# A change to a kernel

A Trainium2 kernel in Tile for eight cores. Each change is traced through the code before it is run; then its result is given, and at the end why.

## The inputs

From the reference program:

~~~python
kernel_name = 'mk_adj_preln_d2_adj_64_eb52b3'
_drawn_inputs = setup_float32
def setup_float32(seed: int = 0):
    np.random.seed(seed)
    _w = jnp.asarray
    def _rec_inputs():
        import jax
        import jax.numpy as jnp
        _gk = jax.random.key(0)
        x = -0.006082 + 1.001 * jax.random.normal(jax.random.fold_in(_gk, 1), (128, 128, 64), jnp.float32)
        _a = jax.random.bernoulli(jax.random.fold_in(_gk, 2), 0.0625, (128, 128, 128))
        _a = jnp.logical_or(_a, jnp.swapaxes(_a, -1, -2))
        _a = jnp.logical_or(_a, jnp.eye(128, dtype=bool))
        _af = _a.astype(jnp.float32)
        _af = _af * jax.random.uniform(jax.random.fold_in(_gk, 3), (128, 128, 128), jnp.float32, 0.05, 4.42607)
        adj = _af
        return x, adj
    x, adj = _rec_inputs()
    def _L0_gnn_setup():
        import jax, jax.numpy as jnp
        import numpy as np
        key = jax.random.key(0)
        ks = jax.random.split(key, 6)
        B, N, F, H, O = (2, 512, 64, 192, 64)
        x = jax.random.normal(ks[0], (B, N, F), dtype=jnp.float32)
        adj = jax.random.normal(ks[1], (B, N, N), dtype=jnp.float32)
        W1 = jax.random.normal(ks[2], (2 * F, H), dtype=jnp.float32) * (1.0 / np.sqrt(2 * F))
        b1 = jax.random.normal(ks[3], (H,), dtype=jnp.float32) * 0.02
        W2 = jax.random.normal(ks[4], (H, O), dtype=jnp.float32) * (1.0 / np.sqrt(H))
        b2 = jax.random.normal(ks[5], (O,), dtype=jnp.float32) * 0.02
        return {'x': x, 'adj': adj, 'W1': W1, 'b1': b1, 'W2': W2, 'b2': b2}
    _L0_gnn_all = _L0_gnn_setup()
    _L0_gnn_in = {k: v for k, v in _L0_gnn_all.items() if k in ('W1', 'b1', 'W2', 'b2', )}
    del _L0_gnn_all
    def _L1_gnn_setup():
        import jax, jax.numpy as jnp
        import numpy as np
        B, N, F_IN, F_OUT = (32, 2048, 64, 64)
        key = jax.random.key(0)
        k1, k2, k3 = jax.random.split(key, 3)
        vertices = jax.random.normal(k1, (B, N, F_IN), dtype=jnp.float32)
        g_mat = jax.random.uniform(k2, (B, N, N), dtype=jnp.float32)
        W = jax.random.normal(k3, (F_OUT, F_IN), dtype=jnp.float32) * (1.0 / np.sqrt(F_IN))
        return {'vertices': vertices, 'g_mat': g_mat, 'W': W}
    _L1_gnn_all = _L1_gnn_setup()
    _L1_gnn_in = {k: v for k, v in _L1_gnn_all.items() if k in ('W', )}
    del _L1_gnn_all
    return {
        "x": x,
        "adj": adj,
        "L0_gnn_W1": _L0_gnn_in["W1"],
        "L0_gnn_b1": _L0_gnn_in["b1"],
        "L0_gnn_W2": _L0_gnn_in["W2"],
        "L0_gnn_b2": _L0_gnn_in["b2"],
        "L1_gnn_W": _L1_gnn_in["W"],
    }
def setup_float32(seed=0):
    import zlib
    import numpy as np
    out = dict(_drawn_inputs(seed))
    spreads = {}
    factors = {}
    for name, (base, spread) in spreads.items():
        noise = np.random.default_rng([zlib.crc32(name.encode()), seed]).standard_normal(out[name].shape)
        drawn = base * np.exp(spread * noise) if base else spread * noise
        out[name] = jnp.asarray(drawn.astype(out[name].dtype))
    for name, factor in factors.items():
        out[name] = (out[name] * factor).astype(out[name].dtype)
    return out
def setup_inputs():
    return {k: jnp.asarray(v).astype(jnp.bfloat16) for k, v in setup_float32(0).items()}
~~~

## The kernel

This version passes the check below.

~~~python
from contextlib import ExitStack
import concourse.bass as bass
from concourse import mybir
from concourse.masks import make_identity, make_upper_triangular
BF = mybir.dt.bfloat16
F32 = mybir.dt.float32
ALU = mybir.AluOpType
ACTF = mybir.ActivationFunctionType
ENG = mybir.EngineType
NG = 16
NP = 8
F = 64
H = 192
T0 = 19
EB = 128
NON = 512.0
GROUPS = [[0], [1, 2], [3, 4], [5, 6], [7]]
SLOTG = [[0], [1, 2], [3, 4], [5, 6, 7]]
POOLT = ()
LAG = 3
FBP = 3
XH = T0 // 2
CHUNKS = ["A0", "B0", "A1", "B1", "XA", "XB", "L"]
def input_shard_spec():
    s = ("core_a", "core_b", "hbm")
    return {"x": (s, None, None), "adj": (s, None, None)}
def kernel(tc, ins, outs):
    nc = tc.nc
    x, adj, out = ins["x"], ins["adj"], outs[0]
    w1, b1, w2, b2, wl1 = (ins[k] for k in ("L0_gnn_W1", "L0_gnn_b1", "L0_gnn_W2", "L0_gnn_b2", "L1_gnn_W"))
    mm = nc.tensor.matmul
    kw = dict(skip_group_check=True)
    act = nc.scalar.activation
    dve, pool = nc.vector, nc.gpsimd
    with ExitStack() as es:
        cst = es.enter_context(tc.sbuf_pool(name="cst", bufs=1))
        wk = es.enter_context(tc.sbuf_pool(name="wk", bufs=2))
        wk3 = es.enter_context(tc.sbuf_pool(name="wk3", bufs=3))
        ev = es.enter_context(tc.sbuf_pool(name="ev", bufs=4))
        pg = es.enter_context(tc.psum_pool(name="pg", bufs=2))
        pa = es.enter_context(tc.psum_pool(name="pa", bufs=2))
        pm = es.enter_context(tc.psum_pool(name="pm", bufs=2))
        A = cst.tile([128, NG, 128], BF, name="A")
        X = cst.tile([128, NG, F], BF, name="X")
        W1 = cst.tile([128, 2, H], BF, name="W1")
        W2t = cst.tile([128, F], BF, name="W2t")
        W2bd = cst.tile([128, 128], BF, name="W2bd")
        Wn = cst.tile([128, 128], BF, name="Wn")
        b2r = cst.tile([128, 2, F], BF, name="b2r")
        b2p = cst.tile([128, 2, F], BF, name="b2p")
        b1b = cst.tile([128, 448], BF, name="b1b")
        h2s = [cst.tile([128, 192], BF, name=f"h2_{k}") for k in range(2)]
        b1T = cst.tile([128, 256], BF, name="b1T")
        W2x = cst.tile([128, F], BF, name="W2x")
        RC = cst.tile([128, 448], BF, name="RC")
        RN = cst.tile([128, 448], BF, name="RN")
        LP = cst.tile([128, 512], BF, name="LP")
        b1r = cst.tile([128, H], BF, name="b1r")
        VC = cst.tile([128, 128], BF, name="VC")
        ident = cst.tile([128, 128], BF, name="ident")
        tri = cst.tile([128, 128], BF, name="tri")
        stri = cst.tile([128, 128], BF, name="stri")
        trb = cst.tile([128, 128], BF, name="trb")
        iot = cst.tile([128, EB], F32, name="iot")
        iob = cst.tile([128, EB], F32, name="iob")
        o128 = cst.tile([128, 128], BF, name="o128")
        zero = cst.tile([128, 1], F32, name="zero")
        warm = cst.tile([128, 1], F32, name="warm")
        mhalf = cst.tile([128, NG], F32, name="mhalf")
        m128 = cst.tile([128, 128], BF, name="m128")
        one = cst.tile([128, 1], BF, name="one")
        S1 = cst.tile([128, H], BF, name="S1")
        W1bT = cst.tile([128, 256], BF, name="W1bT")
        WTbd = cst.tile([128, 128], BF, name="WTbd")
        XR = cst.tile([128, NG, F], F32, name="XR")
        adjT = cst.tile([128, NG * 128], BF, name="adjT")
        RK = cst.tile([128, NG * 128], BF, name="RK")
        mk = cst.tile([128, NG * 128], BF, name="mk")
        mvx = cst.tile([128, NG, 2], F32, name="mvx")
        rsx = cst.tile([128, NG], F32, name="rsx")
        mks = cst.tile([128, NG * 128], BF, name="mks")
        ne = cst.tile([128, NG], F32, name="ne")
        offs = cst.tile([128, 2, NG], F32, name="offs")
        offb = cst.tile([128, NG], BF, name="offb")
        E8 = [cst.tile([128, 8, 2, F], BF, name=f"E8_{p}") for p in range(NP)]
        def adj_load(eng, a, b):
            eng.dma_start(out=A[:, a:b, :], in_=adj[a:b].rearrange("g j k -> j g k"))
        def x_load(eng, a, b):
            eng.dma_start(out=X[:, a:b, :], in_=x[a:b].rearrange("g j f -> j g f"))
        def gcols(g, n=1):
            return slice(g * 128, (g + n) * 128)
        def layernorm_stats(xin, n, tag):
            st = wk.tile([128, n, 6], F32, name=f"st{tag}")
            mv = wk.tile([128, n, 2], F32, name=f"mv{tag}")
            for g in range(n):
                dve.bn_stats(out=st[:, g, :], in_=xin[:, g, :])
            for g in range(n):
                dve.bn_aggr(out=mv[:, g, :], in_=st[:, g, :])
            rs = wk.tile([128, n], F32, name=f"rs{tag}")
            pool.tensor_scalar(rs[:], mv[:, :, 1], 1e-5, None, op0=ALU.add)
            pool.tensor_tensor(rs[:], rs[:], mhalf[:, 0:n], op=ALU.pow)
            return mv, rs
        def ranks(grp):
            g0, n = 2 * grp[0], 2 * len(grp)
            c = gcols(g0, n)
            yield "P"
            pt = pm.tile([128, n * 128], BF, name="pt", tag="mp")
            for g in range(n):
                nc.tensor.transpose(pt[:, gcols(g)], A[:, g0 + g, :], ident[:])
            yield "E"
            act(adjT[:, c], pt[:], ACTF.Copy)
            yield "E"
            dve.tensor_scalar(mk[:, c], adjT[:, c], 0.0, None, op0=ALU.is_gt)
            yield "P"
            pr = pm.tile([128, n * 128], F32, name="pr", tag="mp")
            mm(pr[:], lhsT=trb[:], rhs=mk[:, c], start=True, stop=True)
            yield "E"
            act(RK[:, c], pr[:], ACTF.Copy, bias=NON)
            yield "E"
            dve.tensor_scalar(mks[:, c], RK[:, c], float(T0), None, op0=ALU.is_lt)
        def degrees(g0, n):
            yield "P"
            pd = pm.tile([128, n], F32, name="pd", tag="mp")
            for g in range(n):
                mm(pd[:, g : g + 1], lhsT=mk[:, gcols(g0 + g)], rhs=one[:], start=(g == 0), stop=True, **kw)
            yield "E"
            dve.tensor_scalar(ne[:, g0 : g0 + n], pd[:], float(T0), float(-T0), op0=ALU.min, op1=ALU.add)
            ov = wk.tile([128, n], BF, name="ov")
            dve.tensor_scalar(ov[:], pd[:], float(-T0), 0.0, op0=ALU.add, op1=ALU.max)
            yield "P"
            pf = pm.tile([128, 2, n], F32, name="pf", tag="mp")
            mm(pf[:, 0, :], lhsT=stri[:], rhs=ov[:], start=True, stop=True, **kw)
            mm(pf[:, 1, :], lhsT=tri[:], rhs=ov[:], start=False, stop=True, **kw)
            yield "E"
            act(offs[:, :, g0 : g0 + n], pf[:], ACTF.Copy)
            pool.tensor_copy(offb[:, g0 : g0 + n], offs[:, 0, g0 : g0 + n])
        def overflow_edges(grp, lohi, lob, res, pfx="", RK=RK):
            g0, n = 2 * grp[0], 2 * len(grp)
            pl = cst if pfx else wk
            yield "P"
            pk = pm.tile([128, n * 128], BF, name="pk", tag="mp")
            for g in range(n):
                nc.tensor.transpose(pk[:, gcols(g)], RK[:, gcols(g0 + g)], ident[:])
            yield "E"
            rkN = pl.tile([128, n, 128], BF, name=pfx + "rkN")
            act(rkN[:].rearrange("p g k -> p (g k)"), pk[:], ACTF.Copy)
            jl = pl.tile([128, n, EB], BF, name=pfx + "jl")
            jh = pl.tile([128, n, EB], BF, name=pfx + "jh")
            J = pl.tile([128, n, EB], BF, name=pfx + "J")
            for g in range(n):
                for k, t in ((0, jl), (1, jh)):
                    pool.tensor_scalar(t[:, g, :], iot[:], lohi[:, k, g0 + g : g0 + g + 1], None, op0=ALU.is_ge)
                pool.tensor_tensor(J[:, g, :], jl[:, g, :], jh[:, g, :], op=ALU.subtract)
                yield "E"
            yield "E"
            yield "P"
            pj = pm.tile([128, n * 128], BF, name="pj", tag="mp")
            for g in range(n):
                nc.tensor.transpose(pj[:, gcols(g)], J[:, g, :], ident[:])
            yield "E"
            JT = pl.tile([128, n, 128], BF, name=pfx + "JT")
            act(JT[:].rearrange("p g j -> p (g j)"), pj[:], ACTF.Copy)
            yield "P"
            pq = pm.tile([128, n, EB], F32, name="pq", tag="mp")
            for g in range(n):
                mm(pq[:, g, :], lhsT=rkN[:, g, :], rhs=J[:, g, :], start=(g == 0), stop=False, **kw)
                mm(pq[:, g, :], lhsT=lob[:, g0 + g : g0 + g + 1].broadcast_to([128, 128]), rhs=J[:, g, :], start=False, stop=True, **kw)
            yield "E"
            K = pl.tile([128, n, EB], BF, name=pfx + "K")
            dve.tensor_tensor(K[:], pq[:], iob[:].unsqueeze(1).broadcast_to([128, n, EB]), op=ALU.is_equal)
            for i, p in enumerate(grp):
                res[p] = (J, JT, K, 2 * i)
        def moments(g0, n):
            yield "E"
            st = wk.tile([128, n, 6], F32, name="sta")
            for g in range(0, n, 4):
                if g:
                    yield "E"
                m = min(g + 4, n)
                for u in range(g, m):
                    dve.bn_stats(out=st[:, u, :], in_=X[:, g0 + u, :])
                for u in range(g, m):
                    dve.bn_aggr(out=mvx[:, g0 + u, :], in_=st[:, u, :])
            c = slice(g0, g0 + n)
            pool.tensor_scalar(rsx[:, c], mvx[:, c, 1], 1e-5, None, op0=ALU.add)
            pool.tensor_tensor(rsx[:, c], rsx[:, c], mhalf[:, 0:n], op=ALU.pow)
        def nodes(p, res, pfx="", X=X, mvx=mvx, rsx=rsx):
            pl = cst if pfx else wk3
            yield "E"
            u = slice(2 * p, 2 * p + 2)
            hn = pl.tile([128, 2, F], BF, name=pfx + "hn")
            if p > 0:
                xm = pl.tile([128, 2, F], F32, name="xma")
                pool.tensor_tensor(xm[:], X[:, u, :], mvx[:, u, 0:1].broadcast_to([128, 2, F]), op=ALU.subtract)
                pool.tensor_tensor(hn[:], xm[:], rsx[:, u].unsqueeze(2).broadcast_to([128, 2, F]), op=ALU.mult)
                yield "E"
            else:
                for g in range(2):
                    dve.tensor_scalar(hn[:, g, :], X[:, 2 * p + g, :], mvx[:, 2 * p + g, 0:1], rsx[:, 2 * p + g : 2 * p + g + 1], op0=ALU.subtract, op1=ALU.mult)
            yield "P"
            ph = pm.tile([128, 128], BF, name="ph", tag="mp")
            nc.tensor.transpose(ph[:], hn[:].rearrange("p g f -> p (g f)"), ident[:])
            def bias():
                pc = pm.tile([128, 448], F32, name="pc", tag="mp")
                mm(pc[:], lhsT=m128[:], rhs=b1b[:], start=True, stop=False)
                return pc
            pc = bias() if p == 0 and not pfx else None
            yield "E"
            hT = pl.tile([128, 128], BF, name=pfx + "hT")
            dve.tensor_scalar(hT[:], ph[:], 0.0, None, op0=ALU.max)
            yield "P"
            pc = pc or bias()
            mm(pc[:], lhsT=hT[:], rhs=RC[:], start=False, stop=True)
            yield "E"
            C = pl.tile([128, 448], BF, name=pfx + "C")
            act(C[:], pc[:], ACTF.Copy)
            d = res.setdefault(p, {})
            d["C"], d["hT"] = C, hT
            if not pfx:
                yield "P"
                pat = pm.tile([128, 512], F32, name="pat", tag="mp")
                for b in range(4):
                    mm(pat[:, gcols(b)], lhsT=LP[:, gcols(b)], rhs=hT[:], start=True, stop=True, **kw)
                yield "E"
                aT = pl.tile([128, 512], BF, name="aT")
                act(aT[:], pat[:], ACTF.Copy)
                d["aT"] = aT
            yield "P"
            pan = pm.tile([128, 448], F32, name="pan", tag="mp")
            mm(pan[:], lhsT=hT[:], rhs=RN[:], start=True, stop=True)
            yield "E"
            AN = pl.tile([128, 448], BF, name=pfx + "AN")
            act(AN[:], pan[:], ACTF.Copy)
            if not pfx:
                ra = pl.tile([128, 512], BF, name="ra")
                dve.tensor_scalar(ra[:], aT[:], 0.0, None, op0=ALU.max)
                d["ra"] = ra
            d["AN"] = AN
        def overflow_add(p, ovf, nd, acc, pfx=""):
            J, JT, K, o = ovf[p]
            C, AN = nd[p]["C"], nd[p]["AN"]
            pl = cst if pfx else wk
            yield "P"
            pe = pm.tile([128, 384], F32, name="pe", tag="mp")
            for g in range(2):
                mm(pe[:, gcols(g)], lhsT=C[:, gcols(g)], rhs=K[:, o + g, :], start=(g == 0), stop=False, **kw)
                mm(pe[:, gcols(g)], lhsT=AN[:, gcols(g)], rhs=J[:, o + g, :], start=False, stop=True, **kw)
            for M, oh in ((C, K), (AN, J)):
                for g in range(2):
                    mm(pe[:, 256:384], lhsT=M[:, 256 + 64 * g : 384 + 64 * g], rhs=oh[:, o + g, :], start=False, stop=(M is AN and g == 1), **kw)
            yield "E"
            RO = pl.tile([128, 384], BF, name=pfx + "RO")
            act(RO[:], pe[:], ACTF.Relu, scale=-1.0)
            yield "P"
            py = pm.tile([128, 256], F32, name="py", tag="mp")
            mm(py[:, 0:64], lhsT=RO[:, 0:128], rhs=W2t[:], start=True, stop=False, **kw)
            mm(py[:, 64:128], lhsT=RO[:, 128:256], rhs=W2t[:], start=False, stop=False, **kw)
            mm(py[:, 0:128], lhsT=RO[:, 256:384], rhs=W2bd[:], start=False, stop=True, **kw)
            mm(py[:, 0:128], lhsT=o128[:], rhs=b2r[:].rearrange("p a f -> p (a f)"), start=False, stop=True, **kw)
            mm(py[:, 128:256], lhsT=nd[p]["hT"][:], rhs=VC[:], start=False, stop=False, **kw)
            mm(py[:, 128:256], lhsT=o128[:], rhs=b2p[:].rearrange("p a f -> p (a f)"), start=False, stop=True, **kw)
            yield "E"
            YD = pl.tile([128, 256], BF, name=pfx + "YD")
            act(YD[:], py[:], ACTF.Copy)
            Y, D = YD[:, 0:128], YD[:, 128:256]
            yield "P"
            if pfx:
                fa = pm.tile([128, 128], F32, name="fa", tag="mp")
                for g in range(2):
                    mm(fa[:, g * F : (g + 1) * F], lhsT=JT[:, o + g, :], rhs=Y[:, g * F : (g + 1) * F], start=(g == 0), stop=True, **kw)
                yield "E"
                dve.tensor_tensor(acc[p], fa[:].rearrange("p (g f) -> p g f", g=2), acc[p], op=ALU.add)
                return
            a, ra = acc[p], nd[p]["ra"]
            for g in range(2):
                o1, o2 = slice(g * F, (g + 1) * F), slice(128 + g * F, 128 + (g + 1) * F)
                mm(a[:, o1], lhsT=JT[:, o + g, :], rhs=Y[:, o1], start=False, stop=False, **kw)
                mm(a[:, o1], lhsT=mks[:, gcols(2 * p + g)], rhs=D[:, o1], start=False, stop=False, **kw)
                mm(a[:, o2], lhsT=ra[:, gcols(2 * g)], rhs=W2t[:], start=False, stop=False, **kw)
                mm(a[:, o2], lhsT=ra[:, gcols(2 * g + 1)], rhs=W2bd[:, 0:64], start=False, stop=True, **kw)
        def run(gen):
            for _ in gen:
                pass
        mx = []
        def fallback_count():
            allo = cst.tile([128, 1], F32, name="allo")
            dve.tensor_reduce(allo[:], offs[:, 1, :], axis=mybir.AxisListType.X, op=ALU.max)
            mxi = cst.tile([128, 1], mybir.dt.int32, name="mxi")
            dve.tensor_copy(mxi[:], allo[:])
            mx.append(mxi)
        def fallback():
            m = nc.values_load(mx[0][127:128, 0:1], min_val=0, max_val=128 * 128)
            with tc.If(m > EB, preferred_fallthrough_block=False):
                lohi = cst.tile([128, 2, 2], F32, name="lohi")
                lob = cst.tile([128, 2], BF, name="lob")
                fX = cst.tile([128, 2, F], BF, name="fX")
                fmv = cst.tile([128, 2, 2], F32, name="fmv")
                frs = cst.tile([128, 2], F32, name="frs")
                fRK = cst.tile([128, 256], BF, name="fRK")
                fS = cst.tile([128, 2, F], F32, name="fS")
                RKg = RK[:].rearrange("p (g j) -> p g j", g=NG)
                with tc.For_i(0, NG, 2) as g:
                    two = bass.ds(g, 2)
                    dve.tensor_copy(lohi[:], offs[:, :, two])
                    dve.tensor_copy(fX[:], X[:, two, :])
                    dve.tensor_copy(fmv[:], mvx[:, two, :])
                    dve.tensor_copy(frs[:], rsx[:, two])
                    dve.tensor_copy(fRK[:].rearrange("p (g j) -> p g j", g=2), RKg[:, two, :])
                    dve.memset(fS[:], 0.0)
                    with tc.For_i(EB, m, EB):
                        dve.tensor_scalar(lohi[:], lohi[:], float(-EB), None, op0=ALU.add)
                        dve.tensor_copy(lob[:], lohi[:, 0, :])
                        fo, fn = {}, {}
                        run(overflow_edges([0], lohi, lob, fo, "f", fRK))
                        run(nodes(0, fn, "f", fX, fmv, frs))
                        run(overflow_add(0, fo, fn, {0: fS[:]}, "f"))
                    dve.tensor_tensor(XR[:, two, :], XR[:, two, :], fS[:], op=ALU.add)
        def base(p, acc):
            a = acc[p]
            yield "E"
            for g in range(2):
                xr = XR[:, 2 * p + g, :]
                dve.scalar_tensor_tensor(xr, a[:, 128 + g * F : 192 + g * F], ne[:, 2 * p + g : 2 * p + g + 1], xr, op0=ALU.mult, op1=ALU.add)
            yield "E"
            xr = XR[:, 2 * p : 2 * p + 2, :]
            dve.tensor_tensor(xr, a[:, 0:128].rearrange("p (g f) -> p g f", g=2), xr, op=ALU.add)
        def tail(p, cc):
            xr = XR[:, 2 * p : 2 * p + 2, :]
            yield "E"
            mv, rs = layernorm_stats(xr, 2, "b")
            xm = wk.tile([128, 2, F], F32, name="xm")
            h2 = h2s[p % 2]
            (dve if p == NP - 1 else pool).tensor_tensor(xm[:], xr, mv[:, :, 0:1].broadcast_to([128, 2, F]), op=ALU.subtract)
            yield "E"
            if p < NP - 1:
                yield "E"
                yield "E"
            dve.scalar_tensor_tensor(h2[:].rearrange("p (a f) -> p a f", f=F)[:, 0:3:2, :], xm[:], 0.0, rs[:].unsqueeze(2).broadcast_to([128, 2, F]), op0=ALU.max, op1=ALU.mult)
            yield "P"
            pg2 = pm.tile([128, 128], F32, name="pg2", tag="mp")
            for g in range(2):
                mm(pg2[:], lhsT=h2[:, 64 * g : 64 * g + 128], rhs=adjT[:, gcols(2 * p + g)], start=(g == 0), stop=(g == 1))
            yield "E"
            agT = wk.tile([128, 128], BF, name="agT")
            act(agT[:], pg2[:], ACTF.Copy)
            yield "P"
            po = pm.tile([128, 128], F32, name="po", tag="mp")
            mm(po[:], lhsT=agT[:], rhs=WTbd[:], start=True, stop=True, **kw)
            yield "E"
            y = cst.tile([128, 2, F], BF, name=f"y{p}")
            dve.tensor_tensor(y[:], po[:].rearrange("p (g f) -> p g f", g=2), xr, op=ALU.add)
            cc.remote_dma_broadcast_einops(E8[p][:], y[:], remote_sem=cc.sems[p], repeat="R p g f -> S p R g f")
        G = {}
        gdone = {}
        of_pair = {p: gi for gi, grp in enumerate(GROUPS) for p in grp}
        slotg = {p: gi for gi, grp in enumerate(SLOTG) for p in grp}
        def slot(gi, t):
            grp = SLOTG[gi]
            n = 256 * len(grp)
            if gi not in G:
                G[gi] = wk.tile([128, T0, n], BF, name="G")
            rk = RK[:, 256 * grp[0] : 256 * grp[0] + n]
            (pool if gi and t in POOLT else dve).tensor_scalar(G[gi][:, t, :], rk, float(t), None, op0=ALU.is_equal)
            gdone[gi] = t + 1
        def slots_upto(gi, t):
            for u in range(gdone.get(gi, 0), t):
                slot(gi, u)
        acc, nd, ovf = {}, {}, {}
        def gather(p, ch):
            gi = slotg[p]
            slots_upto(gi, {"0": 8, "1": 16, "A": 2 * XH, "B": 2 * XH, "L": T0}[ch[-1]])
            j0 = 256 * SLOTG[gi].index(p)
            C = nd[p]["C"]
            gp = pg.tile([128, 8, 128], F32, name="gp")
            px = None
            def gsl(g, u, m):
                return G[gi][:, u : u + m, j0 + g * 128 : j0 + (g + 1) * 128]
            def halves(dst, g, u, m):
                cx = C[:, 256 + 128 * g : 320 + 128 * g]
                for k in range(2):
                    mm(dst(k), lhsT=cx, rhs=gsl(g, u + k * XH, m), start=True, stop=True, **kw)
            if ch == "L":
                for g in range(2):
                    mm(gp[:, 4 * g : 4 * g + 3, :], lhsT=C[:, gcols(g)], rhs=gsl(g, 16, 3), start=True, stop=True, **kw)
                for g in range(2):
                    halves(lambda k: gp[64 * k : 64 * k + 64, 4 * g + 3, :], g, 8, 1)
                px = pm.tile([128, 128], F32, name="px", tag="mp")
                for g in range(2):
                    mm(px[64 * g : 64 * g + 64, :], lhsT=C[:, 256 + 128 * g : 320 + 128 * g], rhs=gsl(g, T0 - 1, 1), start=True, stop=True, **kw)
            elif ch[0] == "X":
                for u in (0, 4):
                    halves(lambda k: gp[64 * k : 64 * k + 64, u : u + 4, :], "AB".index(ch[1]), u, 4)
            else:
                g, t0 = "AB".index(ch[0]), 8 * int(ch[1])
                for u in (0, 4):
                    mm(gp[:, u : u + 4, :], lhsT=C[:, gcols(g)], rhs=gsl(g, t0 + u, 4), start=True, stop=True, **kw)
            return gp, px
        def evac(p, ch, gp):
            gp, px = gp
            Et = ev.tile([128, 8, 128], BF, name="E")
            act(Et[:], gp[:], ACTF.Copy)
            Em = None
            if px is not None:
                Em = wk.tile([128, 128], BF, name="Em")
                act(Em[:], px[:], ACTF.Copy)
            return Et, Em
        def slotmax(p, ch, Et):
            Et, Em = Et
            aT = nd[p]["aT"]
            R = ev.tile([128, 8, 128], BF, name="R")
            Rm = None
            if ch == "L":
                for g in range(2):
                    dve.tensor_tensor(R[:, 4 * g : 4 * g + 3, :], Et[:, 4 * g : 4 * g + 3, :], aT[:, gcols(2 * g)].unsqueeze(1).broadcast_to([128, 3, 128]), op=ALU.max)
                dve.tensor_tensor(R[:, 3:8:4, :], Et[:, 3:8:4, :], aT[:].rearrange("p (a j) -> p a j", a=4)[:, 1:4:2, :], op=ALU.max)
                Rm = wk.tile([128, 128], BF, name="Rm")
                for g in range(2):
                    h = slice(64 * g, 64 * g + 64)
                    dve.tensor_tensor(Rm[h, :], Em[h, :], aT[h, gcols(2 * g + 1)], op=ALU.max)
            else:
                b = {"A": 0, "B": 2}.get(ch[0], 1 if ch == "XA" else 3)
                dve.tensor_tensor(R[:], Et[:], aT[:, gcols(b)].unsqueeze(1).broadcast_to([128, 8, 128]), op=ALU.max)
            return R, Rm
        def slotsum(p, ch, R):
            R, Rm = R
            first = p not in acc
            if first:
                acc[p] = pa.tile([128, 512], F32, name="acc")
            a = acc[p]
            for u in range(8):
                if ch == "L":
                    g, w = u // 4, W2x if u % 4 == 3 else W2t
                elif ch[0] == "X":
                    g, w = "AB".index(ch[1]), W2x
                else:
                    g, w = "AB".index(ch[0]), W2t
                mm(a[:, g * F : (g + 1) * F], lhsT=R[:, u, :], rhs=w[:], start=first and u == 0, stop=False, **kw)
            if Rm is not None:
                mm(a[:, 0:128], lhsT=Rm[:], rhs=W2bd[:], start=False, stop=False, **kw)
        order = {ENG.PE, ENG.Activation, ENG.DVE, ENG.Pool}
        with tc.collective(replica_groups=[list(range(8))], shared_outs=[e[:] for e in E8], sems=8) as cc, tc.manual_schedule(engines=order):
            adj_load(nc.sync, 0, 2)
            for d in (0, 64):
                nc.scalar.dma_start(out=W1[d : d + 64, :, :], in_=w1[:, :].rearrange("(a f) h -> f a h", a=2))
            x_load(nc.sync, 0, 2)
            make_identity(nc, ident[:])
            make_upper_triangular(nc, tri[:])
            dve.memset(zero[:], 0.0)
            dve.memset(Wn[:], 0.0)
            for t in (RC, LP):
                dve.memset(t[:], 0.0)
            act(warm[:], zero[:], ACTF.Copy)
            nc.sync.dma_start(out=b1r[:], in_=b1[:].unsqueeze(0).broadcast_to([128, H]))
            nc.sync.dma_start(out=W2t[:], in_=w2[0:128, :])
            for d in (0, 64):
                nc.sync.dma_start(out=W2x[d : d + 64, :], in_=w2[128:192, :])
            adj_load(nc.sync, 2, 6)
            x_load(nc.sync, 2, 16)
            nc.sync.dma_start(out=b2r[:], in_=b2[:].unsqueeze(0).unsqueeze(0).broadcast_to([128, 2, F]))
            for d in (0, 64):
                nc.sync.dma_start(out=Wn[d : d + 64, d : d + 64], in_=wl1[:, :])
            adj_load(nc.sync, 6, 10)
            adj_load(nc.sync, 10, 16)
            dve.tensor_tensor(stri[:], tri[:], ident[:], op=ALU.subtract)
            dve.scalar_tensor_tensor(trb[:], ident[:], -NON, stri[:], op0=ALU.mult, op1=ALU.add)
            pool.memset(m128[:], -1.0 / 128.0)
            pool.memset(mhalf[:], -0.5)
            pool.memset(b1b[:, 320:384], 0.0)
            def upto(gen, k):
                for _ in range(k):
                    next(gen, None)
            rg, lg, ng = ranks(GROUPS[0]), moments(0, 2), nodes(0, nd)
            upto(rg, 2)
            run(lg)
            upto(rg, 2)
            dve.tensor_tensor(S1[:], W1[:, 0, :], W1[:, 1, :], op=ALU.add)
            for g in range(2):
                h = slice(64 * g, 64 * g + 64)
                act(RC[h, gcols(g)], W1[h, 1, 0:128], ACTF.Copy)
                act(RC[h, 256 + 128 * g : 320 + 128 * g], W1[h, 1, 128:H], ACTF.Copy)
                pool.tensor_copy(b1b[:, gcols(g)], b1r[:, 0:128])
                pool.tensor_copy(b1b[:, 256 + 128 * g : 320 + 128 * g], b1r[:, 128:H])
            upto(rg, 1)
            upto(ng, 2)
            run(rg)
            for g in range(2):
                h = slice(64 * g, 64 * g + 64)
                dve.tensor_copy(LP[h, gcols(2 * g)], S1[h, 0:128])
                dve.tensor_copy(LP[h, gcols(2 * g + 1)].rearrange("p (a f) -> p a f", a=2), S1[h, 128:H].unsqueeze(1).broadcast_to([64, 2, 64]))
            pool.memset(RN[:], 0.0)
            pool.memset(o128[:], 1.0 / 128.0)
            pool.memset(one[:], 1.0)
            for g in range(2):
                h = slice(64 * g, 64 * g + 64)
                pool.tensor_scalar(RN[h, gcols(g)], S1[h, 0:128], -1.0, None, op0=ALU.mult)
                pool.tensor_scalar(RN[h, 256 + 128 * g : 320 + 128 * g], S1[h, 128:H], -1.0, None, op0=ALU.mult)
            pool.iota(iot[:], pattern=[[1, EB]], base=0, channel_multiplier=0, allow_small_or_imprecise_dtypes=True)
            pool.iota(iob[:], pattern=[[1, EB]], base=T0, channel_multiplier=0, allow_small_or_imprecise_dtypes=True)
            pool.memset(W2bd[:], 0.0)
            for d in (0, 64):
                pool.tensor_copy(W2bd[d : d + 64, d : d + 64], W2x[d : d + 64, :])
            for t in h2s:
                pool.memset(t[:], 0.0)
            pool.dma_start(out=XR[:], in_=x.rearrange("g j f -> j g f"))
            upto(ng, 3)
            slots_upto(0, 4)
            upto(ng, 2)
            upto(ng, 1)
            slots_upto(0, 8)
            def weights():
                yield "P"
                pw = pm.tile([128, 640], BF, name="pw", tag="mp")
                nc.tensor.transpose(pw[:, 384:512], b1r[:, 0:128], ident[:])
                nc.tensor.transpose(pw[0:64, 512:640], b1r[:, 128:H], ident[:])
                nc.tensor.transpose(pw[:, 0:128], W1[:, 1, 0:128], ident[:])
                nc.tensor.transpose(pw[0:64, 128:256], W1[:, 1, 128:H], ident[:])
                nc.tensor.transpose(pw[:, 256:384], Wn[:], ident[:])
                yield "E"
                act(W1bT[:, 0:128], pw[:, 0:128], ACTF.Copy)
                act(W1bT[0:64, 128:256], pw[0:64, 128:256], ACTF.Copy)
                act(WTbd[:], pw[:, 256:384], ACTF.Copy)
                dve.tensor_copy(b1T[:, 0:128], pw[:, 384:512])
                dve.tensor_copy(b1T[0:64, 128:256], pw[0:64, 512:640])
                dve.memset(VC[:], 0.0)
                yield "P"
                pv = pm.tile([128, 2, F], F32, name="pv", tag="mp")
                for k, wT in enumerate((W1bT, b1T)):
                    mm(pv[:, k, :], lhsT=wT[:, 0:128], rhs=W2t[:], start=(k == 0), stop=False, **kw)
                    mm(pv[:, k, :], lhsT=wT[0:64, 128:256], rhs=W2bd[0:64, 0:64], start=False, stop=True, **kw)
                yield "E"
                for d in (0, 64):
                    act(VC[d : d + 64, d : d + 64], pv[d : d + 64, 0, :], ACTF.Copy, scale=-1.0)
                dve.tensor_tensor(b2p[:], pv[:, 1:2, :].broadcast_to([128, 2, F]), b2r[:], op=ALU.add)
            side = []
            done = set()
            def both(a, b):
                yield from a
                yield from b
            def add(key, gen, *needs):
                side.append([key, gen, None, needs])
            def ready(st):
                if not all(k in done for k in st[3]):
                    return None
                if st[2] is None:
                    st[2] = next(st[1])
                return st[2]
            def advance(st):
                st[2] = next(st[1], None)
                if st[2] is None:
                    side.remove(st)
                    done.add(st[0])
            def force(*keys):
                for st in list(side):
                    if st[0] in keys and st in side:
                        force(*st[3])
                        ready(st)
                        while st in side:
                            advance(st)
            def phase(ph, limit):
                k = 0
                for st in list(side):
                    if k == limit:
                        break
                    if ready(st) == ph:
                        advance(st)
                        k += 1
            add("w", weights())
            side.append(["n0", ng, "P", ("w",)])
            add("ln", moments(2, NG - 2))
            add("r1", ranks(GROUPS[1]))
            add("d0", degrees(0, 2))
            add("n1", nodes(1, nd), "ln")
            add("e0", overflow_edges(GROUPS[0], offs, offb, ovf), "d0")
            for k in range(2, len(GROUPS)):
                add(f"r{k}", ranks(GROUPS[k]))
            add("d1", degrees(2, NG - 2), *[f"r{k}" for k in range(1, len(GROUPS))])
            flow = [(p, ch) for p in range(NP) for ch in CHUNKS]
            N = len(flow)
            nchk = len(CHUNKS)
            gp, Et, R = {}, {}, {}
            for i in range(N + LAG):
                p, c = divmod(i, nchk)
                if i < N:
                    gi = of_pair[p]
                    if c == 0:
                        if p:
                            force(f"n{p}", *[f"r{of_pair[q]}" for q in SLOTG[slotg[p]]])
                        if p == FBP:
                            fallback()
                            done.add("fb")
                        add(f"o{p}", overflow_add(p, ovf, nd, acc), f"e{gi}", f"n{p}", f"s{p}")
                        if p == 0:
                            add("e1", overflow_edges(GROUPS[1], offs, offb, ovf), "d1")
                        elif p + 1 < NP:
                            add(f"n{p + 1}", nodes(p + 1, nd), "ln")
                            if gi + 1 < len(GROUPS) and GROUPS[gi][0] == p:
                                add(f"e{gi + 1}", overflow_edges(GROUPS[gi + 1], offs, offb, ovf), "d1")
                    if p == FBP - 1 and c == 2:
                        force("d1")
                        fallback_count()
                    gp[i] = gather(*flow[i])
                phase("P", 2)
                if i >= LAG:
                    q, d = divmod(i - LAG, nchk)
                    if d == 0 and q >= 2:
                        force(f"b{q - 2}")
                    slotsum(*flow[i - LAG], R.pop(i - LAG))
                    if d == 0:
                        done.add(f"s{q}")
                    if d == nchk - 1:
                        side.insert(0, [f"b{q}", base(q, acc), None, (f"o{q}", "d1")])
                        side.insert(1, [f"t{q}", tail(q, cc), None, (f"b{q}", f"t{q - 1}" if q else "fb")])
                if i < N:
                    Et[i] = evac(*flow[i], gp.pop(i))
                if 1 <= i <= N:
                    R[i - 1] = slotmax(*flow[i - 1], Et.pop(i - 1))
                phase("E", 99)
                if i < N:
                    si = slotg[p]
                    grp = SLOTG[si]
                    if gdone[si] < T0:
                        slots_upto(si, min(T0, gdone[si] + 2))
                    elif si + 1 < len(SLOTG) and all(f"r{of_pair[q]}" in done for q in SLOTG[si + 1]):
                        k = (p - grp[0]) * nchk + c + 1
                        slots_upto(si + 1, -(-T0 * k // (nchk * len(grp))))
            while side:
                phase("P", 2)
                phase("E", 99)
            ov = out.rearrange("(r g) j f -> j r g f", r=8)
            for p in range(NP):
                cc.wait_inc(cc.sems[p], 16, acquire=[E8[p][:]])
                for g in range(2):
                    nc.sync.dma_start(out=ov[:, :, 2 * p + g, :], in_=E8[p][:, :, g, :])
~~~

## The check

Each version is built for the chip and then run in the instruction-level simulator with its race detector on. The run must end, and the outputs must be finite and agree with the reference within bounds. A version can fail by a data race, a semaphore race, a deadlock, NaN or inf, wrong values, a read of memory that it has not written, or a refusal by the build. The simulator fills memory that was never written with NaN and refuses most reads of bytes that still belong to an earlier tile. Tile gives a tile its slot at its first write; tiles of one tag take their slots in the order in which the code first writes them, while other ready work may be reordered; a deadlock over slots is found when the kernel is built.

## Change 1, to the kernel above

~~~diff
--- before.py
+++ after.py
@@ -46,8 +46,7 @@
         W2t = cst.tile([128, F], BF, name="W2t")
         W2bd = cst.tile([128, 128], BF, name="W2bd")
         Wn = cst.tile([128, 128], BF, name="Wn")
-        b2r = cst.tile([128, 2, F], BF, name="b2r")
-        b2p = cst.tile([128, 2, F], BF, name="b2p")
+        b22 = cst.tile([128, 256], BF, name="b22")
         b1b = cst.tile([128, 448], BF, name="b1b")
         h2s = [cst.tile([128, 192], BF, name=f"h2_{k}") for k in range(2)]
         b1T = cst.tile([128, 256], BF, name="b1T")
@@ -173,10 +172,10 @@
         def moments(g0, n):
             yield "E"
             st = wk.tile([128, n, 6], F32, name="sta")
-            for g in range(0, n, 4):
+            for g in range(0, n, 2):
                 if g:
                     yield "E"
-                m = min(g + 4, n)
+                m = min(g + 2, n)
                 for u in range(g, m):
                     dve.bn_stats(out=st[:, u, :], in_=X[:, g0 + u, :])
                 for u in range(g, m):
@@ -204,16 +203,24 @@
                 pc = pm.tile([128, 448], F32, name="pc", tag="mp")
                 mm(pc[:], lhsT=m128[:], rhs=b1b[:], start=True, stop=False)
                 return pc
+            late = p >= 3
             pc = bias() if p == 0 and not pfx else None
             yield "E"
             hT = pl.tile([128, 128], BF, name=pfx + "hT")
             dve.tensor_scalar(hT[:], ph[:], 0.0, None, op0=ALU.max)
             yield "P"
-            pc = pc or bias()
-            mm(pc[:], lhsT=hT[:], rhs=RC[:], start=False, stop=True)
+            if late:
+                pc = pm.tile([128, 448], F32, name="pc", tag="mp")
+                mm(pc[:], lhsT=hT[:], rhs=RC[:], start=True, stop=True)
+            else:
+                pc = pc or bias()
+                mm(pc[:], lhsT=hT[:], rhs=RC[:], start=False, stop=True)
             yield "E"
             C = pl.tile([128, 448], BF, name=pfx + "C")
-            act(C[:], pc[:], ACTF.Copy)
+            if late:
+                dve.tensor_tensor(C[:], pc[:], b1b[:], op=ALU.subtract)
+            else:
+                act(C[:], pc[:], ACTF.Copy)
             d = res.setdefault(p, {})
             d["C"], d["hT"] = C, hT
             if not pfx:
@@ -256,12 +263,16 @@
             mm(py[:, 0:64], lhsT=RO[:, 0:128], rhs=W2t[:], start=True, stop=False, **kw)
             mm(py[:, 64:128], lhsT=RO[:, 128:256], rhs=W2t[:], start=False, stop=False, **kw)
             mm(py[:, 0:128], lhsT=RO[:, 256:384], rhs=W2bd[:], start=False, stop=True, **kw)
-            mm(py[:, 0:128], lhsT=o128[:], rhs=b2r[:].rearrange("p a f -> p (a f)"), start=False, stop=True, **kw)
-            mm(py[:, 128:256], lhsT=nd[p]["hT"][:], rhs=VC[:], start=False, stop=False, **kw)
-            mm(py[:, 128:256], lhsT=o128[:], rhs=b2p[:].rearrange("p a f -> p (a f)"), start=False, stop=True, **kw)
+            late = p >= 3
+            mm(py[:, 128:256], lhsT=nd[p]["hT"][:], rhs=VC[:], start=False, stop=late, **kw)
+            if not late:
+                mm(py[:], lhsT=o128[:], rhs=b22[:], start=False, stop=True, **kw)
             yield "E"
             YD = pl.tile([128, 256], BF, name=pfx + "YD")
-            act(YD[:], py[:], ACTF.Copy)
+            if late:
+                dve.tensor_tensor(YD[:], py[:], b22[:], op=ALU.add)
+            else:
+                act(YD[:], py[:], ACTF.Copy)
             Y, D = YD[:, 0:128], YD[:, 128:256]
             yield "P"
             if pfx:
@@ -399,11 +410,7 @@
             gp, px = gp
             Et = ev.tile([128, 8, 128], BF, name="E")
             act(Et[:], gp[:], ACTF.Copy)
-            Em = None
-            if px is not None:
-                Em = wk.tile([128, 128], BF, name="Em")
-                act(Em[:], px[:], ACTF.Copy)
-            return Et, Em
+            return Et, px
         def slotmax(p, ch, Et):
             Et, Em = Et
             aT = nd[p]["aT"]
@@ -456,7 +463,7 @@
                 nc.sync.dma_start(out=W2x[d : d + 64, :], in_=w2[128:192, :])
             adj_load(nc.sync, 2, 6)
             x_load(nc.sync, 2, 16)
-            nc.sync.dma_start(out=b2r[:], in_=b2[:].unsqueeze(0).unsqueeze(0).broadcast_to([128, 2, F]))
+            nc.sync.dma_start(out=b22[:, 0:128].rearrange("p (a f) -> p a f", a=2), in_=b2[:].unsqueeze(0).unsqueeze(0).broadcast_to([128, 2, F]))
             for d in (0, 64):
                 nc.sync.dma_start(out=Wn[d : d + 64, d : d + 64], in_=wl1[:, :])
             adj_load(nc.sync, 6, 10)
@@ -530,7 +537,7 @@
                 yield "E"
                 for d in (0, 64):
                     act(VC[d : d + 64, d : d + 64], pv[d : d + 64, 0, :], ACTF.Copy, scale=-1.0)
-                dve.tensor_tensor(b2p[:], pv[:, 1:2, :].broadcast_to([128, 2, F]), b2r[:], op=ALU.add)
+                dve.tensor_tensor(b22[:, 128:256].rearrange("p (a f) -> p a f", a=2), pv[:, 1:2, :].broadcast_to([128, 2, F]), b22[:, 0:128].rearrange("p (a f) -> p a f", a=2), op=ALU.add)
             side = []
             done = set()
             def both(a, b):
@@ -566,13 +573,14 @@
                         k += 1
             add("w", weights())
             side.append(["n0", ng, "P", ("w",)])
-            add("ln", moments(2, NG - 2))
+            add("l1", moments(2, 2))
             add("r1", ranks(GROUPS[1]))
             add("d0", degrees(0, 2))
-            add("n1", nodes(1, nd), "ln")
+            add("n1", nodes(1, nd), "l1")
             add("e0", overflow_edges(GROUPS[0], offs, offb, ovf), "d0")
             for k in range(2, len(GROUPS)):
                 add(f"r{k}", ranks(GROUPS[k]))
+            add("ln", moments(4, NG - 4), "n1")
             add("d1", degrees(2, NG - 2), *[f"r{k}" for k in range(1, len(GROUPS))])
             flow = [(p, ch) for p in range(NP) for ch in CHUNKS]
             N = len(flow)
@@ -593,7 +601,7 @@
                             add("e1", overflow_edges(GROUPS[1], offs, offb, ovf), "d1")
                         elif p + 1 < NP:
                             add(f"n{p + 1}", nodes(p + 1, nd), "ln")
-                            if gi + 1 < len(GROUPS) and GROUPS[gi][0] == p:
+                            if gi + 1 < len(GROUPS) and GROUPS[gi][-1] == p:
                                 add(f"e{gi + 1}", overflow_edges(GROUPS[gi + 1], offs, offb, ovf), "d1")
                     if p == FBP - 1 and c == 2:
                         force("d1")
@@ -609,7 +617,7 @@
                         done.add(f"s{q}")
                     if d == nchk - 1:
                         side.insert(0, [f"b{q}", base(q, acc), None, (f"o{q}", "d1")])
-                        side.insert(1, [f"t{q}", tail(q, cc), None, (f"b{q}", f"t{q - 1}" if q else "fb")])
+                        side.insert(1, [f"t{q}", tail(q, cc), None, (f"b{q}", f"t{q - 1}" if 0 < q <= FBP else "fb")])
                 if i < N:
                     Et[i] = evac(*flow[i], gp.pop(i))
                 if 1 <= i <= N:
@@ -619,7 +627,7 @@
                     si = slotg[p]
                     grp = SLOTG[si]
                     if gdone[si] < T0:
-                        slots_upto(si, min(T0, gdone[si] + 2))
+                        slots_upto(si, min(T0, gdone[si] + 4))
                     elif si + 1 < len(SLOTG) and all(f"r{of_pair[q]}" in done for q in SLOTG[si + 1]):
                         k = (p - grp[0]) * nchk + c + 1
                         slots_upto(si + 1, -(-T0 * k // (nchk * len(grp))))
~~~

### Trace

1. Hunks in order.
   - `b2r`, `b2p` become halves of `b22` [128, 256].
   - `moments` steps by 2.
   - `nodes`, p >= 3: no bias matmul; DVE subtracts `b1b` from PSUM `pc`.
   - `overflow_add`: one 256-column bias matmul when early; a DVE add of `b22` when late.
   - `evac` hands on `px` (tag "mp", 2 banks) in place of SBUF `Em`.
   - The `b2` DMA and the `weights` line fill the `b22` halves.
   - `ln` splits into `l1` = moments(2, 2) and `ln` = moments(4, 12), which needs "n1".
   - `e{gi+1}` is added at a group's last pair.
   - `t{q}` for q > 3 needs only "fb", besides `b{q}`.
   - Slot filling advances by 4.

2. `b22` writers: the DMA fills 0:128 and `weights` fills 128:256 from `pv` (PSUM) plus `b22[:, 0:128]` (SBUF). Both halves view as [128, 2, 64]. The first full reader is o0, which needs n0, which needs "w". So both halves are written, under that name, before any read.

3. Does the merged matmul give the same sum? `o128` is 1/128 and all 128 rows of `b22` are equal, so each row receives b2 on the left and b2p on the right. `py` takes 1024 bytes, one bank. Only its first matmul has `start=True`. The Trainium skill's PSUM page says this clears the bank's bits, so the later regions first overwrite and then add; the right half is written by `VC` before the bias. In the late branch `py + b22` adds the same row. One input is in PSUM and one in SBUF, legal on DVE.

4. Late C: the old matmul added -(1/128) · 128 · b1b, that is -b1b; the new line subtracts b1b. Columns 0:256, 256:320 and 384:448 are copied and 320:384 is zeroed, so all 448 are written. The fallback calls `nodes(0, ...)` and `overflow_add(0, ...)`, so late is False there and its bias matmuls remain.

5. Moments: l1 covers groups 2 and 3, exactly what n1 reads. ln covers 4 to 15, read from n2 on. `force("n2")` at p = 2 forces ln, which forces n1 and l1; there is no cycle. n3 is forced before `fallback()`, so all of `mvx` and `rsx` is written by then. `mhalf[:, 0:12]` is in range.

6. The riskiest place is `px`. Its readers are now `tensor_tensor(Rm[h, :], Em[h, :], aT[h, ...])`, one iteration later on DVE, and "mp" has two slots. Can a third tile wait on `px` while DVE waits on that tile? Take i = 6. The gather writes `px`, and phase P writes at most two tiles, X and Y. X takes the other slot; its earlier owner was read in the E phase of an earlier iteration. Y needs a slot. Tile allocates from the free slots, so Y may take the one that X frees. X's readers stand in phase E of i = 6, in list order ahead of Y's, and need no PE work after X. Y then proceeds without `px`.

7. Iteration 7: `force` runs a generator serially, and each "mp" tile is read in the E step after its P step, so one rotating slot suffices. Phase P then writes two more tiles; the second can wait for `px`, freed by `slotmax(6)`, which needs only `Et` and `aT`, both already issued. The last L, i = 55, is read at i = 56, where no force runs.

8. Middle trip, i = 20 to 21: the `px` of p = 2 lives across `fallback()`. Inside, `pk`, `pj`, `pq`, `ph`, `pc`, `pan`, `pe`, `py`, `fa` follow one another, one live at a time, so one slot is enough. `acc` and `E` tiles also span that block. `px` and `aT` share the partition slices 0:64 and 64:128; only one input is PSUM. This closes.

9. Tails without the chain: `h2s[p % 2]` is shared by t2 and t4, so is t4's write able to fall between t2's write and its matmuls? Fallback ends at i = 21. An early tail takes six iterations: t0 21 to 26, t1 27 to 32, t2 33 to 38, with h2 written near 36 and read near 37. b4 enters at i = 37, so t4 starts at 38 at the earliest and writes h2 at 41. t3 runs 39 to 44; t5 starts at 45 or later and writes at 48. t6 starts at 52 or later and writes at 55; t4, with b4 forced by 45, reads near 50. t7 writes near 60, after t5, with b5 forced by 52, has read near 56. At most two tails hold `xm` or `agT`, which have two slots. Each send has its own `cc.sems[p]` and `y{p}`, so completion out of order matters to no wait.

10. Later e groups: o3 needs e2, added at p = 2; o5 needs e3, added at 4; o7 needs e4, added at 6. Each key exists before its user. `J` has two slots: e3 begins at i = 28, while e1's last reader o2 is issued near i = 25. Formerly e3 began at 21, so the pressure falls.

11. `wk3` with three slots: does n4's `hT` need n1's slot before o1 has read it? The P work ahead of d1 is about 20 steps at two an iteration, so d1 falls near i = 11, e1 ends near 19 and o1 near 23. n4 is added at 21 and writes `hT` near 23, after o1's `py` matmuls near 21. The margin is small, but o1 stands ahead of n4 in the list, and neither e2 nor n2 competes sooner than before. n6 and n7 need o3 and o4, issued near 27 and 34, against 37 and 44.

12. Slots by 4: `min(T0, ...)` caps at 19. Group 1 uses the second G slot and waits for r1 in `done`. This closes.

13. Weighing: no fault is certain. The riskiest new access is the DVE read of `px`, closed by the free second slot and by X's readers preceding Y's. The remaining doubt is a slot cycle at build, should slots rotate strictly. The forecast is a pass.

Verdict before the run: it passes the check (chance of passing: 73 in 100).

### Result

The version deadlocked.

~~~text
concourse.bass_interp.DeadlockException: Deadlock detected!
Tile pk_1059 (needed by I-1019, BassTileConditionalBlock from kernel.py::304) is waiting for a slot of tag 'mp' of pool 'pm' (bufs=2); only 1 of that tag's slots is held (by px_971), but this control-flow block can't start until as many are free as its body uses.
If the tiles on a line above must be live at the same time, raise bufs= for their tag or give some of them another tag.
Core 0, ins I-1126, InstMatmult from kernel.py::407 deadlocked waiting for instruction I-1019, BassTileConditionalBlock from kernel.py::304 to start in instruction I-1126
Core 0, ins I-1127, InstMatmult from kernel.py::407 deadlocked waiting for instruction I-1126, InstMatmult from kernel.py::407 to start in instruction I-1127
Core 0, ins I-1129, InstMatmult from kernel.py::253 deadlocked waiting for instruction I-1121, InstMatmult from kernel.py::281 to start in instruction I-1129
Core 0, ins I-1129, InstMatmult from kernel.py::253 deadlocked waiting for instruction I-1127, InstMatmult from kernel.py::407 to start in instruction I-1129
Core 0, ins I-1130, InstMatmult from kernel.py::254 deadlocked waiting for instruction I-1129, InstMatmult from kernel.py::253 to start in instruction I-1130
Core 0, ins I-1130, InstMatmult from kernel.py::254 deadlocked waiting for instruction I-1121, InstMatmult from kernel.py::281 to start in instruction I-1130
Core 0, ins I-1131, InstMatmult from kernel.py::253 deadlocked waiting for instruction I-1130, InstMatmult from kernel.py::254 to start in instruction I-1131
Core 0, ins I-1131, InstMatmult from kernel.py::253 deadlocked waiting for instruction I-1121, InstMatmult from kernel.py::281 to start in instruction I-1131
Core 0, ins I-1132, InstMatmult from kernel.py::254 deadlocked waiting for instruction I-1131, InstMatmult from kernel.py::253 to start in instruction I-1132
Core 0, ins I-1132, InstMatmult from kernel.py::254 deadlocked waiting for instruction I-1130, InstMatmult from /op
~~~

## Trying a fix

The message says that `px_971` holds one of the two slots of tag 'mp', while the conditional block, the `tc.If` of `fallback()`, cannot start until as many are free as its body uses. Its first such tile is `pk_1059`. By the code `px_971` is likely the tile of p = 2, ch "L", written at i = 20. `return Et, px` makes its last reader `slotmax`, issued at i = 21, after `fallback()`. The matmul I-1126 waits for the block, and that `slotmax` stands behind it on DVE. Step 8 counted one live tile inside and called one slot enough; the block wants both before it starts. A repair can end this `px` before i = 21. Copying it to `Em` in `evac` for pair `FBP - 1` does so; every other `px` keeps the direct read.

~~~diff
--- before.py
+++ after.py
@@ -411,4 +411,8 @@
             Et = ev.tile([128, 8, 128], BF, name="E")
             act(Et[:], gp[:], ACTF.Copy)
+            if px is not None and p == FBP - 1:
+                Em = wk.tile([128, 128], BF, name="Em")
+                act(Em[:], px[:], ACTF.Copy)
+                return Et, Em
             return Et, px
         def slotmax(p, ch, Et):
~~~

The copy is issued at i = 20, before the block, and the side generators read their 'mp' tiles in phase E of the same iteration, so both slots can be free. `Em` costs two slots of 256 bytes per partition, as before the change. The other `px` tiles meet only `force` or phase P, where one slot rotates. Hidden risk: `hT` of n4; recounting puts o1's `py` at i = 22, ahead of it. A pass is likely. Chance of passing: 86 in 100.

The patched version passed the check.

The run confirms that freeing `px` of pair `FBP - 1` before `fallback()` lets the block start, and that the check reports no second fault behind it; it was not run on a chip. The patch cures the fault for the check. It gives up the direct PSUM read for one pair, adding back one ACT copy and tag `Em`. Reading `px` in `Rm`'s max before i = 21 is another place to mend. The other hunks were not tested alone.

## Why change 1 failed

A conditional block is scheduled as one unit, and by the message it starts only when as many slots of a tag are free as its body uses. Here one free slot did not suffice, so the body uses both. `manual_schedule` keeps DVE in the printed order, so a DVE read issued after `fallback()` cannot free a slot for it. In the first kernel `act(Em[:], px[:], ACTF.Copy)` in `evac` stood ahead of the block.

On a chip. The build stops while the instructions are being ordered, so no program exists and nothing reaches a chip.

The trace in hindsight. Step 8 found the right place and closed it wrongly: "one live at a time, so one slot is enough". It took the tiles live at one moment in the body as the need of the whole block. Having seen that `px` lives across `fallback()`, it should have asked whether the block can start while `px` holds a slot, and on which side of `fallback()` the reader stands.

Step 13 repeats the error with "closed by the free second slot". It looked for the risk in strict slot rotation, which the message does not name.

Steps 6 and 7 hold for straight-line code, and the other trips of "L" meet no conditional block. The iteration estimates in steps 9 and 11 played no part in this failure; the patched version leaves those schedules in place and passes.

To carry over. When a change delays the last read of a pooled tile, check whether a conditional block that uses the same tag now falls between the tile's write and that read. Count the slots the whole block needs at its start, not the tiles live at one moment inside it.
